# A change to a kernel

A Trainium2 kernel in raw Bass. Each change is traced through the code before it is run; then its result is given, and at the end why.

## The inputs

From the reference program:

~~~python
kernel_name = 'mk_metaformer_d2_conv_nhwc512_r4_e36d92'
~~~

The reference program's inputs, by name, type and shape:

~~~text
x: float32 [8, 32, 64, 128]
L0_conv_w1r: float32 [32, 32, 32, 32]
L0_conv_w1i: float32 [32, 32, 32, 32]
L0_conv_w2r: float32 [32, 32, 32, 32]
L0_conv_w2i: float32 [32, 32, 32, 32]
L1_conv_lin_w: float32 [4, 128, 128]
L1_conv_lin_b: float32 [4, 128]
L1_conv_bn_g: float32 [4, 128]
L1_conv_bn_b: float32 [4, 128]
L1_conv_bn_m: float32 [4, 128]
L1_conv_bn_v: float32 [4, 128]
L1_ffn_Wg: float32 [128, 8]
L1_ffn_bg: float32 [8]
L1_ffn_W1: float32 [8, 128, 512]
L1_ffn_b1: float32 [8, 512]
L1_ffn_W2: float32 [8, 256, 128]
L1_ffn_b2: float32 [8, 128]
~~~

## The kernel

This version passes the check below. Parts that the changes do not touch are left out, as marked.

~~~python
from contextlib import ExitStack
import numpy as np
import concourse.bass as bass
from concourse import mybir
F32 = mybir.dt.float32
F32R = mybir.dt.float32r
BF16 = mybir.dt.bfloat16
I32 = mybir.dt.int32
U32 = mybir.dt.uint32
ALU = mybir.AluOpType
ACT = mybir.ActivationFunctionType
AXX = mybir.AxisListType.X
P = 128
B, H, W, C = 8, 32, 64, 128
# ... lines 15 to 37 left out
NP2 = HP // 2
# ... lines 39 to 85 left out
def build(nc, t, out):
    with ExitStack() as ctx:
# ... lines 88 to 94 left out
        ident = sb("ident", [P, P])
# ... lines 96 to 100 left out
        mixed = spectral_conv(nc, t, sb, pb, sem, x_sb, ident, minus_half, routing, par_rows, s_par)
        routing.allocate(sb)
        with ExitStack() as a:
            weights = synthesis_and_weights(nc, t, sb, pb, sem, ident, minus_half, a, mixed, par_rows, s_par, routing)
            opcode_and_spikes(nc, t, sb, pb, sem, x_sb, ident, minus_half, weights, slots, routing)
        experts(nc, t, sb, pb, sem, x_sb, ident, slots, routing, out)
# ... lines 107 to 122 left out
        self.orders = kept[:, 0:8].rearrange("p a f -> p (a f)").rearrange("p (b h r m) -> p b h r m", b=B, h=HP, r=2)
# ... lines 124 to 164 left out
def spectral_conv(nc, t, sb, pb, sem, x_sb, ident, minus_half, routing, par_rows, s_par):
    coef = nc.dram_tensor("coefficients", [H, L, M // MQ, MQ * RB], F32, kind="Internal").ap()
    mixed = nc.dram_tensor("mixed", [2, L2, P, M // 4 * 16], F32, kind="Internal").ap()
    with ExitStack() as both:
# ... lines 169 to 172 left out
        with ExitStack() as a:
# ... lines 174 to 203 left out
            with nc.Block() as block:
                @block.sync
                def _(sp):
                    sp.dma_start(ident[:, :], t["identity"]).then_inc(s_const, 16)
# ... lines 208 to 264 left out
                def _(pe):
# ... lines 266 to 270 left out
                    for pair in range(B // 2):
                        for k in range(2):
                            g0 = (pair * 2 + k) * G
                            def transposes(g):
                                pe.wait_ge(s_yT, g0 + g + 1)
                                for q in range(G):
                                    ins = nc.tensor.transpose(ps_t[:, g % 2, q * P:(q + 1) * P],
                                                              x_sb[:, (pair * 2 + k) * HP + g * G + q, 0:C], ident[:, :])
# ... lines 279 to 439 left out
def synthesis_and_weights(nc, t, sb, pb, sem, ident, minus_half, keep, mixed, par_rows, s_par, routing):
# ... lines 441 to 444 left out
    einv = sb("einv", [P, 2 * C], at=keep)
    orders = routing.orders.rearrange("p b h r (m j) -> p m r b h j", j=4)
    with ExitStack() as a:
# ... lines 448 to 476 left out
        with nc.Block() as block:
            @block.sync
            def _(sp):
                sp.dma_start(lw[:, :, :], t["L1_conv_lin_w"].rearrange("i d c -> d i c")).then_inc(s_load, 16)
                sp.dma_start(psyn[:, :, :], t["legendre_synthesis"].rearrange("p (m q) -> p m q", m=M)).then_inc(s_psyn, 16)
                sp.dma_start(einv[:, :], t["fourier_inverse"]).then_inc(s_einv, 16)
# ... lines 483 to 527 left out
            def _(pe):
                pe.wait_ge(s_par, 80)
                nc.tensor.transpose(ps_p[:, :], par_rows[:, :], ident[0:20, 0:20]).then_inc(s_pt, 1)
                pe.wait_ge(s_scaled, 1)
                for i in range(4):
                    nc.tensor.transpose(ps_w[:, i * C:(i + 1) * C], lw[:, i, :], ident[:, :])
                for i in range(4):
                    ins = nc.tensor.transpose(ps_b[:, i * C:(i + 1) * C], bpart[:, i, :], ident[:, :])
# ... lines 536 to 547 left out
    return wqkv, wo, bias, ones, einv, s_einv
def opcode_and_spikes(nc, t, sb, pb, sem, x_sb, ident, minus_half, weights, slots, routing):
    wqkv, wo, bias, ones, einv, s_einv = weights
# ... lines 551 to 556 left out
    with ExitStack() as a:
# ... lines 558 to 584 left out
        ps_kv = pb("ps_kv", [P, 2, G * C], at=a)
        ps_o = pb("ps_o", [P, 512], at=a)
        ps_y = pb("ps_y2", [P, 512], at=a)
# ... lines 588 to 593 left out
        before = sb("before", [P, P], BF16, at=a)
# ... lines 595 to 629 left out
        s_ca = sem("c_added")
# ... lines 631 to 669 left out
        s_kvm = sem("e_key_values_masked")
# ... lines 671 to 674 left out
        s_y = sem("e_output_projected")
        s_sgy = sem("e_output_signs")
# ... lines 677 to 688 left out
        def grid_bank(u):
            return (ps_o if u % 2 == 0 else ps_y)[:, :]
        def orders_turned(pe, i, g):
            need(pe, s_chT, (i - 1) * 2 + g + 1)
            for q in range(G):
                ins = nc.tensor.transpose(ps_kv[:, g, q * P:(q + 1) * P],
                                          h_sb[:, g * G + q, 2 * i:2 * i + 2].rearrange("p h r m -> p (h r m)"), ident[:, :])
            ins.then_inc(s_ct, 1)
        def orders_copied(act, i, g):
            act.wait_ge(s_ct, i * 2 + g + 1)
            need(act, s_cg, ((i - 1) * 2 + g) * 2 + 2)
            nc.scalar.activation(hT[:, g, :], ps_kv[:, g, :], ACT.Copy).then_inc(s_chT, 1)
        def grid(pe, i, g):
            pe.wait_ge(s_chT, i * 2 + g + 1)
            for h in range(2):
                u = (i * 2 + g) * 2 + h
                need(pe, s_ca, u - 1)
                for q in range(2):
                    at = (h * 2 + q) * P
                    ins = nc.tensor.matmul(grid_bank(u)[:, q * 2 * C:(q + 1) * 2 * C], hT[:, g, at:at + P], einv[:, :],
                                           start=True, stop=True)
                ins.then_inc(s_cg, 1)
        def grid_added(dve, i):
            for n in range(4):
# ... lines 713 to 715 left out
                nc.vector.tensor_tensor(rows, rows, grid_bank(u).rearrange("p (b j c) -> p b j c", b=2, j=2), ALU.add).then_inc(s_ca, 1)
        def statistics(dve, n):
            finish_statistics(dve, n, grid_rows(dve, n), None)
        def grid_rows(dve, n):
            return RowStatistics(nc, st, tile(n), lambda q: dve.wait_ge(s_ca, n * 4 + 4) if q == 0 else None)
# ... lines 721 to 828 left out
            assert chain.n == START_LINKS, chain.n
        def route_turned_over(dve, v):
            chain = Chain(dve, s_rspot, v * PLACE_LINKS + START_LINKS)
            wide = lambda x: x.unsqueeze(1).broadcast_to([P, NT, PAIRS])
            nc.vector.scalar_tensor_tensor(base[:, 0:1], upto[:, 1, 15 + PAIRS:], float(P), base[:, 0:1], ALU.mult, ALU.add)
            nc.vector.scalar_tensor_tensor(end[:, 0, :], fresh[:, :], float(P), start[:, :], ALU.mult, ALU.add)
            nc.vector.tensor_tensor(back[:, :], opened[:, :], start[:, :], ALU.subtract)
            chain.link(nc.vector.tensor_tensor(place[:, 0], ps_rank[:, 0:NT * PAIRS].rearrange("p (q e) -> p q e", e=PAIRS),
                                               wide(fill[:, :]), ALU.add))
            nc.vector.scalar_tensor_tensor(fill[:, :], fresh[:, :], -float(P), filled[:, :], ALU.mult, ALU.add)
            chain.link(nc.vector.scalar_tensor_tensor(place[:, 1], place[:, 0], 0.0, wide(back[:, :]), ALU.is_lt, ALU.mult))
            assert chain.n + START_LINKS == HALF_LINKS, chain.n
        def route_place(dve, v):
            chain = Chain(dve, s_rspot, v * PLACE_LINKS + HALF_LINKS)
            wide = lambda x: x.unsqueeze(1).broadcast_to([P, NT, PAIRS])
            chain.link(nc.vector.tensor_tensor(place[:, 0], place[:, 0], wide(start[:, :]), ALU.add))
            chain.link(nc.vector.tensor_tensor(place[:, 0], place[:, 0], place[:, 1], ALU.add))
            chain.link(nc.vector.tensor_tensor(place[:, 0], place[:, 0], chosen[:, 0:NT, :], ALU.mult))
            dve.sem_inc(s_ranked, 1)
            nc.vector.tensor_tensor(end[:, 1, :], end[:, 0, :], opened[:, :], ALU.subtract)
            chain.link(nc.vector.tensor_reduce(spot[:, :], place[:, 0], AXX, ALU.add))
            chain.link(nc.vector.scalar_tensor_tensor(end[:, 1, :], fresh[:, :], 0.0, end[:, 1, :], ALU.is_gt, ALU.mult))
            nc.vector.tensor_copy(routing.pos[:, bass.ds(v * NT, NT)], spot[:, :]).then_inc(s_placed, 1)
            chain.link(nc.vector.tensor_tensor(opened[:, :], opened[:, :], end[:, 1, :], ALU.add))
            assert chain.n + HALF_LINKS == PLACE_LINKS, chain.n
        def weights_folded(dve):
            dve.wait_ge(routing.s_raw, 160)
            dve.wait_ge(routing.s_last, 64)
            for k in range(4):
                nc.vector.tensor_tensor(routing.raw[0:C - 1, k], routing.raw[0:C - 1, k], routing.last[:, k], ALU.subtract).then_inc(s_folded, 1)
        def weights_rest(dve):
            for k in range(4):
                dve.wait_ge(s_wh, k + 1)
                nc.vector.tensor_tensor(routing.lower[:, k], routing.raw[:, k], routing.upper[:, k].bitcast(F32), ALU.subtract).then_inc(s_wl, 1)
        def weights_upper(act):
            for k in range(4):
                act.wait_ge(s_folded, k + 1)
                nc.scalar.activation(routing.upper[:, k], routing.raw[:, k], ACT.Copy).then_inc(s_wh, 1)
        def projected(dve, w, b):
            k = w * B + b
            dve.wait_ge(s_sq, k + 1)
            if b < LAST:
                state = ps_q[:, :, 0:3 * C]
                nc.vector.scalar_tensor_tensor(state, sig_q[:, b % 2], 0.0, state, ALU.is_le, ALU.mult).then_inc(s_rq, 1)
            need(dve, s_o, k - B + 1)
            nc.vector.tensor_scalar(spk[:, b], sig_q[:, b % 2], 0.0, None, ALU.max).then_inc(s_spk, 1)
        def masked(dve, w, bp):
            n = w * 4 + bp
            dve.wait_ge(s_kv, n + 1)
            need(dve, s_o, 2 * n - 2)
            for ip in range(2):
                ins = nc.vector.scalar_tensor_tensor(kvm[:, bp % 2, ip], ps_kv[:, ip], float(4 ** bp), mask[:, :], ALU.mult, ALU.mult)
            ins.then_inc(s_kvm, 1)
        def attended(dve, w, b):
            k = w * B + b
            dve.wait_ge(s_sgo, k + 1)
            if b < LAST:
                state = ps_o[:, 0:2 * P]
                nc.vector.scalar_tensor_tensor(state, sig_o[:, b % 2], 0.0, state, ALU.is_le, ALU.mult).then_inc(s_ro, 1)
            need(dve, s_y, k - 1)
            nc.vector.tensor_scalar(so[:, b % 2], sig_o[:, b % 2], 0.0, float(2 ** b), ALU.max, ALU.mult).then_inc(s_so, 1)
        def output(dve, w, b):
            if b < LAST:
                dve.wait_ge(s_sgy, w * B + b + 1)
                state = ps_y[:, 0:2 * C]
                nc.vector.scalar_tensor_tensor(state, sig_y[:, b % 2], 0.0, state, ALU.is_le, ALU.mult).then_inc(s_ryr, 1)
        def add_into(out, lhs, rhs, first):
            return nc.tensor.matmul(out, lhs, rhs, start=first, stop=True, skip_group_check=True)
        def project(pe, w, b):
            k = w * B + b
            if b % 2 == 0:
                pe.wait_ge(s_zT, w * G + b // 2 + 1)
            if b:
                pe.wait_ge(s_rq, w * LAST + b)
            else:
                need(pe, s_sq, k)
            for j in range(2):
                q, dst = 2 * b + j, ps_q[:, j]
                add_into(dst[:, 0:P], wqkv[:, 0:C], zT[:, q, :], b == 0)
                add_into(dst[:, 0:P], bias[:, 0:C], ones[:, b, :], False)
# ... lines 909 to 914 stand in the diff
            for n in range(4):
                b, j = 2 * bp + n // 2, n % 2
                for ip in range(2):
                    rows = slice(64 * ip, 64 * ip + 64)
                    ins = nc.tensor.matmul(ps_kv[:, ip, n * C:(n + 1) * C], spk[rows, b, j, C:2 * C],
                                           spk[rows, b, j, 2 * C:3 * C], start=True, stop=True)
            ins.then_inc(s_kv, 1)
        def attend(pe, w, b):
            pe.wait_ge(s_kvm, w * 4 + b // 2 + 1)
            if b:
                pe.wait_ge(s_ro, w * LAST + b)
            else:
                need(pe, s_sgo, w * B)
            for j in range(2):
                for ip in range(2):
                    n = (b % 2) * 2 + j
                    ins = add_into(ps_o[:, j * P + ip * 64:j * P + ip * 64 + 64],
                                   kvm[:, (b // 2) % 2, ip, n * C:(n + 1) * C],
                                   spk[:, b, j, ip * 64:ip * 64 + 64], b + j + ip == 0)
            ins.then_inc(s_o, 1)
        def project_out(pe, w, b):
            pe.wait_ge(s_so, w * B + b + 1)
            if b:
                pe.wait_ge(s_ryr, w * LAST + b)
            else:
                need(pe, s_sgy, w * B)
            for j in range(2):
                dst = ps_y[:, j * C:(j + 1) * C]
                for n in range(3):
                    add_into(dst, so[:, b % 2, j * P:(j + 1) * P], wo[:, n, :], b + j + n == 0)
                ins = add_into(dst, ones[:, b, :], bias[:, 3 * C:4 * C], False)
            ins.then_inc(s_y, 1)
        def turn(pe, w, g):
            pe.wait_ge(s_z, w * G + g + 1)
            need(pe, s_zT, w * G + g)
            if g == 0:
                need(pe, s_rz, (w - 3) * G + 3)
            for q in range(G):
                ins = nc.tensor.transpose(ps_t[:, 0, q * P:(q + 1) * P], z[:, g * G + q, :], ident[:, :])
            ins.then_inc(s_tr, 1)
        def route_turn(pe, v, g):
            pe.wait_ge(s_ry, v * G + g + 1)
            if g == 0:
                pe.wait_ge(s_zT, min(v + 3, NP2) * G)
                need(pe, s_rz, v * G - 1)
            elif g == 1:
                need(pe, s_ranked, v)
            else:
                pe.wait_ge(s_rz, v * G + g - 1)
            for q in range(G):
                ins = nc.tensor.transpose(ps_t[:, g % 2, q * P:(q + 1) * P], r_y[:, g * G + q, :], ident[:, :])
            ins.then_inc(s_rt, 1)
        def route_logits(pe, v):
            pe.wait_ge(s_rz, v * G + 4)
            for q in range(NT):
                ins = nc.tensor.matmul(ps_log[:, q * E:(q + 1) * E], rT[:, q, :], wg[:, :], start=True, stop=True)
            ins.then_inc(s_lg, 1)
        def route_rank(pe, v):
            pe.wait_ge(s_ch, v + 1)
            nc.tensor.matmul(ps_rank, before[:, :], chosen[:, :, :].rearrange("p q e -> p (q e)"), start=True, stop=False)
            for d in range(1, NT + 1):
                ins = nc.tensor.matmul(ps_rank[:, d * PAIRS:], every[:, :],
                                       chosen[:, 0:NT + 1 - d, :].rearrange("p q e -> p (q e)"), start=False, stop=(d == NT))
            ins.then_inc(s_rk, 1)
        def scatter(pool, w, q0, q1):
            if q0 == 0:
                pool.wait_ge(s_placed, w + 1)
                pool.wait_ge(s_paid, w + 1)
                if w == 0:
                    pool.wait_ge(routing.s_clear, 16 * 4)
            for q in range(q0, q1):
                routing.scatter(nc, slots, x_sb, w, q)
        def add_output(pool, w, b):
            pool.wait_ge(s_sy, w * B + b + 1)
            rows = xv[:, b, w, :, :]
            nc.gpsimd.tensor_tensor(rows, rows, sy[:, b % 2], ALU.add).then_inc(s_x, 1)
        def gap_of(pool, v):
            pool.wait_ge(s_ch, v + 1)
            nc.gpsimd.tensor_tensor(gap[:, :], top[:, 1], top[:, 0], ALU.subtract).then_inc(s_gap, 1)
        SHARE_LINKS, POWER_LINKS = 5, 3
# ... lines 995 to 1083 left out
        def sign_attended(act, w, b):
# ... lines 1085 to 1087 left out
            nc.scalar.activation(sig_o[:, b % 2], ps_o[:, 0:2 * P], ACT.Sign, bias=under_one[:, 0:1], scale=2.0 ** (1 - b)).then_inc(s_sgo, 1)
        def sign_output(act, w, b):
# ... lines 1090 to 1093 left out
            nc.scalar.activation(sig_y[:, b % 2], ps_y[:, 0:2 * C], ACT.Sign, bias=under_one[:, 0:1], scale=2.0 ** -b).then_inc(s_sgy, 1)
# ... lines 1095 to 1099 left out
        with nc.Block() as block:
# ... lines 1101 to 1277 left out
                        u_rows(act, n, 0, 10)
                    if b == 0 and r >= 1:
                        exponential(act, r - 1)
                    if b == 1 and n < NP2:
                        u_rows(act, n, 10, NT)
                        x_rows(act, n, 0, 4)
                    if b == 2 and n < NP2:
                        x_rows(act, n, 4, 13)
                    if b == 3 and n < NP2:
                        x_rows(act, n, 13, NT)
                    if b == 3 and r >= 0:
                        route_rows(act, r, 0)
                    if b == 4 and r >= 0:
                        route_rows(act, r, 1)
                        route_major(act, r, 0)
                        route_rows(act, r, 2)
                        route_major(act, r, 1)
                    if b == 5 and r >= 0:
                        route_rows(act, r, 3)
                        route_major(act, r, 2)
                        route_major(act, r, 3)
                    if b == 6 and n < NP2:
                        z_rows(act, n, 0)
                        z_rows(act, n, 1)
                    if b == LAST and n < NP2:
                        z_rows(act, n, 2)
                        major(act, n, 0)
                        z_rows(act, n, 3)
                for i in range(NP2 + 1):
                    for b in range(B):
                        k = (i - 1) * B + b
                        if k >= 0:
                            sign_attended(act, i - 1, b)
                        if k >= 1:
                            sign_output(act, *divmod(k - 1, B))
                        if i < NP2:
                            sign_projected(act, i, b)
                        if k >= 1:
                            spike_output(act, *divmod(k - 1, B))
                        behind(i, b)
                sign_output(act, NP2 - 1, LAST)
                spike_output(act, NP2 - 1, LAST)
                exponential(act, NP2 - 2)
                for g in range(G):
                    route_rows(act, NP2 - 1, g)
                for g in range(G):
                    route_major(act, NP2 - 1, g)
                weights_upper(act)
                exponential(act, NP2 - 1)
            @block.tensor
            def _(pe):
                pe.wait_ge(s_einv, 16)
                for i in range(NP2):
                    for g in range(2):
                        orders_turned(pe, i, g)
                    for g in range(2):
                        grid(pe, i, g)
                pe.wait_ge(s_set, 1)
                turn(pe, 0, 0)
                def beside(i, b):
                    n, r = i + 1, i - 2
                    if b == 0 and r >= 1:
                        route_rank(pe, r - 1)
                    if b in (0, 1, 2) and i < NP2:
                        turn(pe, i, b + 1)
                    if b in (4, 5) and r >= 0:
                        route_turn(pe, r, 2 * b - 8)
                        route_turn(pe, r, 2 * b - 7)
                    if b == 6 and r >= 0:
                        route_logits(pe, r)
                    if b == LAST and n < NP2:
                        turn(pe, n, 0)
                for i in range(NP2 + 1):
                    for b in range(B):
                        k = (i - 1) * B + b
                        if k == 0:
                            pe.wait_ge(s_ca, 4 * NP2)
                        if k >= 0:
                            attend(pe, i - 1, b)
                        if k >= 1:
                            project_out(pe, *divmod(k - 1, B))
                        if i < NP2:
                            project(pe, i, b)
                        if b in (1, 3) and i:
# ... lines 1362 to 1367 stand in the diff
                for g in range(G):
                    route_turn(pe, NP2 - 1, g)
                route_logits(pe, NP2 - 1)
                route_rank(pe, NP2 - 1)
def experts(nc, t, sb, pb, sem, x_sb, ident, slots, routing, out):
    STEPS, SLOTS, RES = 3 * G, 3, 6
    TURNS = SLOT_TILES // STEPS
    SPARE = SLOT_TILES - USED_TILES
    out_rows = out.rearrange("b h w c -> (b h w) c")
    slot_rows = slots.rearrange("(g q p) c -> p g q c", q=G, p=P)
    with ExitStack() as a:
        upper_w, lower_w = routing.upper, routing.lower
        raw, bp = routing.raw, routing.bias
        table = sb("table", [1, SLOT_TILES, 2], I32, at=a)
        pay = sb("pay", [P, SLOTS, G, XW], at=a)
        index = sb("index", [P, SLOTS, G], U32, at=a)
        u = sb("u_rows", [P, SLOTS, G * P], at=a)
        uTh = sb("uTh", [P, SLOTS, G * P], F32R, at=a)
        uTl = sb("uTl", [P, SLOTS, G * P], F32R, at=a)
        sil = sb("sil", [P, 2, 2, DFF], at=a)
        act_rows = sb("act_rows", [P, 2, 2, DFF], at=a)
        aT = sb("aT", [P, 2, 2 * DFF], at=a)
        part = sb("part", [P, G, C], at=a)
        res = sb("res", [P, RES, C], at=a)
        ps_h = pb("ps_h", [P, 2, 2, 2 * DFF], at=a)
        ps_a = pb("ps_a", [P, 2 * DFF], at=a)
        ps_u = pb("ps_u", [P, G * P], at=a)
        ps_y = pb("ps_y3", [P, 2, 512], at=a)
        s_ones = sem("f_ones_set")
        s_table = sem("f_table_loaded")
        s_in = [sem(f"slot_rows_{k}") for k in range(SLOTS)]
        s_beat = sem("f_beat")
        s_prep = sem("slot_normalised")
        s_turn = sem("slot_transposed")
        s_uh = sem("slot_upper")
        s_ul = sem("slot_rest")
        s_h = sem("slot_hidden")
        s_sil = sem("slot_silu")
        s_act = sem("slot_gated")
        s_at = sem("slot_gated_transposed")
        s_ac = sem("slot_gated_copied")
        s_y = sem("slot_expert_out")
        s_bias_a = sem("slot_first_bias_added")
        s_bias_b = sem("slot_second_bias_added")
        s_part = sem("slot_first_added")
        s_o = sem("slot_result")
        s_out = [sem(f"result_scattered_{k}") for k in range(RES)]
        def need(eng, s, value):
            if not isinstance(value, int) or value > 0:
                eng.wait_ge(s, value)
        def one(at):
            return slice(at, at + 1) if isinstance(at, int) else bass.ds(at, 1)
        with nc.Block() as block:
            @block.sync
            def _(sp):
                def load(i, m):
                    g = i * SLOTS + m
                    need(sp, s_o, (g - 2) * G)
                    sp.dma_start(pay[:, m:m + 1], slot_rows[:, one(g)]).then_inc(s_in[m], 16)
                sp.wait_ge(routing.s_sc, NTILES * 16)
                sp.dma_start(table[:, :, :], slots.rearrange("(t p) c -> p t c", p=P)[0:1, :, OFFA:OFFB + 1].bitcast(I32))\
                    .then_inc(s_table, 16)
                for m in range(SLOTS):
                    load(0, m)
                with sp.Fori(1, TURNS) as i:
                    for m in range(SLOTS):
                        load(i, m)
                for k in range(RES):
                    sp.wait_ge(s_out[k], (USED_TILES - k + RES - 1) // RES * 16)
            @block.gpsimd
            def _(pool):
                def prepare(i, m):
                    g = i * SLOTS + m
                    pool.wait_ge(s_in[m], i * 16 + 16)
                    need(pool, s_turn, g - 2)
                    for q in range(G):
                        n = (m - SLOTS) * G + q
                        need(pool, s_out[n % RES], (i * (STEPS // RES) + n // RES + 1) * 16)
                    pool.sem_inc(s_beat, 1)
                    for q in range(G):
# ... lines 1448 to 1471 left out
            def _(dve):
# ... lines 1473 to 1495 left out
                def first_part(i, m):
# ... lines 1497 to 1499 left out
                    nc.vector.scalar_tensor_tensor(part[:, m % G, :], ps_y[:, k, 0:C], row[:, WA:WA + 1], part[:, m % G, :],
                                                   ALU.mult, ALU.add).then_inc(s_part, 1)
                def result(i, m):
# ... lines 1503 to 1505 left out
                    nc.vector.scalar_tensor_tensor(res[:, m % RES, :], ps_y[:, k, C:2 * C], row[:, WB:WB + 1], part[:, m % G, :],
# ... lines 1507 to 1562 left out
            def _(pe):
                def transposes(i, m):
# ... lines 1565 to 1567 left out
                    for q in range(G):
                        ins = nc.tensor.transpose(ps_u[:, q * P:(q + 1) * P], u[:, m, q * P:(q + 1) * P], ident[:, :])
# ... lines 1570 to 1586 left out
                def turn_gated(n, k):
                    pe.wait_ge(s_act, n + 1)
                    need(pe, s_ac, n)
                    for h in range(4):
                        ins = nc.tensor.transpose(ps_a[:, h * P:(h + 1) * P], act_rows[:, k, h // 2, (h % 2) * P:(h % 2 + 1) * P],
                                                  ident[:, :])
                    ins.then_inc(s_at, 1)
                def expert_out(n, k, at):
                    pe.wait_ge(s_ac, n + 1)
                    need(pe, s_o, n - 1)
                    for e in range(2):
                        dst, col = ps_y[:, k, e * C:(e + 1) * C], bass.ds(at[e], C)
# ... lines 1599 to 1658 left out
~~~

## The check

Each version is built for the chip and then run in the instruction-level simulator with its race detector on. The run must end, and the outputs must be finite and agree with the reference within bounds. A version can fail by a data race, a semaphore race, a deadlock, NaN or inf, wrong values, a read of memory that it has not written, or a refusal by the build. The simulator fills memory that was never written with NaN and refuses most reads of bytes that still belong to an earlier tile.

## Change 1, to the kernel above

~~~diff
--- before.py
+++ after.py
@@ -909,6 +909,11 @@
                 add_into(dst[:, P:3 * P], zT[:, q, :], wqkv[:, C:3 * C], False)
                 ins = add_into(dst[:, P:3 * P], ones[:, b, :], bias[:, C:3 * C], False)
             ins.then_inc(s_qkv, 1)
+        def keep_busy(pe, w, b):
+            if w == 0 and b == 0:
+                pe.wait_ge(s_ca, 4 * NP2)
+            for n in range(2 if w == 0 else 1):
+                nc.tensor.matmul((ps_o if n else ps_y)[:, 256:512], ident[:, :], einv[:, :], start=True, stop=True)
         def key_values(pe, w, bp):
             pe.wait_ge(s_spk, w * B + 2 * bp + 2)
             need(pe, s_kvm, w * 4 + bp)
@@ -1362,6 +1367,8 @@
                             key_values(pe, i - 1, b // 2 + 2)
                         if b in (5, 7) and i < NP2:
                             key_values(pe, i, b // 2 - 2)
+                        if i < NP2:
+                            keep_busy(pe, i, b)
                         beside(i, b)
                 project_out(pe, NP2 - 1, LAST)
                 route_rank(pe, NP2 - 2)
~~~

### Trace

1. Hunk 1 adds `keep_busy(pe, w, b)`. It waits on `s_ca` once, at w = 0, b = 0. It then issues one or two matmuls from `ident` and `einv` into columns 256:512 of `ps_y` (n = 0) and, only for w = 0, of `ps_o` (n = 1), with `start=True`. It increments no semaphore. Hunk 2 calls it in the tensor loop after `project` and `key_values` and before `beside`, when `i < NP2`.

2. Operands. `ident` is [128, 128]. `einv` is `[P, 2 * C]`, so 256 columns and 256 fp32 outputs. `ps_o` and `ps_y` are `[P, 512]` fp32, which is 2,048 bytes or one bank each, and 256:512 is in bounds. Who writes `einv` first? The sync DMA does, and the queue begins with `pe.wait_ge(s_einv, 16)`. `ident` is already used by `orders_turned`. The operands are legal and written.

3. Can the early wait on `s_ca` hang? The batch has 8 images of 32×64 pixels, 2,048 rows or 16 tiles each, so HP = 16 and NP2 = 8, giving a wait for 32. The last grid call has u = 31 and already needs `s_ca` ≥ 30. `grid_added` adds four per call, and its final two adds need only grid matmuls already issued. No later product of the tensor queue is needed within that printed loop. Its omitted lines 713-715 are not guessed at. No hang shows.

4. First trips, i = 0. `k = b - 8` is negative, so neither `attend` nor `project_out` runs. After `s_ca` = 32 the vector additions have finished with both banks. The two matmuls per b touch idle banks. At i = 1, b = 0, `attend(0, 0)` starts `ps_o` with `b + j + ip == 0`. The `ps_o` half is harmless, since n = 1 never occurs for w ≥ 1.

5. At i = 1, b = 0, `k` = 0, so `project_out` has not run and `ps_y` is still idle. At i = 1, b = 1, `project_out(0, 0)` writes `ps_y[:, 0:256]` and ends with `.then_inc(s_y, 1)`. ScalarE's `sign_output(0, 0)` then reads `ps_y[:, 0:2 * C]` and increments `s_sgy`. VectorE's `output(0, 0)` reads and writes the same columns and increments `s_ryr`.

6. Does anything hold `keep_busy(1, 1)` until those are done? Between it and `project_out(0, 0)` on the tensor queue stands `project(1, 1)`, which waits for `s_rq` ≥ 1·7 + 1 = 8. That follows `sign_projected(1, 0)`, which ScalarE issues at b = 0, before `sign_output(0, 0)`. `key_values(0, 2)` waits for `s_spk` ≥ 6 and `s_kvm` ≥ 2, both from pass 0. None is `s_sgy` or `s_ryr`. The wait `pe.wait_ge(s_ryr, ...)` comes only in the next `project_out`, after the filler matmul.

7. Columns 256:512 and 0:256 are disjoint, so do they matter to each other? `ps_y` is one bank and the matmul writes all four quadrants. The Trainium skill's PSUM page states that a TensorE write against a ScalarE or VectorE access on one bank × quadrant collides even at disjoint columns, and the chip does not arbitrate. This is an unordered PSUM bank conflict, against both the sign read and the state update.

8. Middle trip, i = 4, b = 3: `project_out(3, 2)` is followed by `project(4, 3)`, whose wait is `s_rq` ≥ 31, then `key_values(3, 3)`, then the filler. Again there is no wait on `s_sgy` or `s_ryr`. Last trip with filler, i = 7, b = 7: `project_out(6, 6)` precedes it, with the same gap. At i = 8 no filler runs.

9. Second question: the written bits. `project_out` passes `start` only at `b + j + n == 0`. For b ≥ 1 it adds onto state kept in `ps_y[:, 0:256]`. The filler's `start=True` clears the bits of the whole bank on every quadrant, by the same page. At i = 1, b = 2, `project_out(0, 1)` then overwrites with its first write to each half, and the membrane state from b = 0 is lost. This happens on every schedule and gives finite, wrong spikes in passes 0 to 6.

10. Weighing. Space, operands and the hang question close. Two faults remain, both from i = 1. The bank conflict at `keep_busy(1, 1)` arises from missing order, and a race detector would meet it during the run. The lost state is certain, but it shows when outputs are compared at the end. The forecast is a PSUM bank conflict first, with wrong values as the alternative if disjoint columns are tolerated.

Verdict before the run: it fails with a data race (chance of passing: 3 in 100).

### Result

The version failed with a data race.

~~~text
PsumBankConflict: PSUM bank conflict (core 0): PE WRITE(ps_y2) and the earlier Activation READ(ps_y2) both use PSUM bank 5, partitions 0-31, and nothing orders them: the earlier instruction is Activation instruction #260 and engine PE is only synchronized with Activation instructions through #247.
Prior Instruction I-5482 : ACT Activation wait:S[e_output_projected]>=1 out=[dt.bfloat16@sig_y_set:[[512, 128], [1, 256]]] in=[dt.float32@ps_y2_set:[[512, 128], [1, 256]], dt.float32@under_one_set:[[1, 128], [1, 1]], 1, 0] func=ActivationFunctionType.Sign  update:S[e_output_signs]++1
Current Instruction I-7308 :  PE Matmult out=[dt.float32@ps_y2_set+256:[[512, 128], [1, 256]]] in=[dt.float32@einv_set:[[256, 128], [1, 256]], dt.float32@ident_set:[[128, 128], [1, 128]]] start_tensor_calc=True stop_tensor_calc=True tile_size=(128, 128) tile_position=(0, 0) 
~~~

## Trying a fix

Steps 5 to 7 found the conflict: PE's Matmult I-7308 on `ps_y2_set+256` meets the earlier Activation I-5482, instruction #260, with PE synchronized only through #247. Step 9's bit clearing also needs a cure. The later product belongs behind `project_out`'s waits and before `s_y`, without `start=True`; elsewhere extra waits would be needed.

~~~diff
--- before.py
+++ after.py
@@ -913,5 +913,5 @@
             if w == 0 and b == 0:
                 pe.wait_ge(s_ca, 4 * NP2)
-            for n in range(2 if w == 0 else 1):
+            for n in range(2):
                 nc.tensor.matmul((ps_o if n else ps_y)[:, 256:512], ident[:, :], einv[:, :], start=True, stop=True)
         def key_values(pe, w, bp):
@@ -944,4 +944,6 @@
             else:
                 need(pe, s_sgy, w * B)
+            if w < NP2 - 1:
+                add_into(ps_y[:, 256:512], ident[:, :], einv[:, :], False)
             for j in range(2):
                 dst = ps_y[:, j * C:(j + 1) * C]
@@ -1368,5 +1370,5 @@
                         if b in (5, 7) and i < NP2:
                             key_values(pe, i, b // 2 - 2)
-                        if i < NP2:
+                        if i == 0:
                             keep_busy(pe, i, b)
                         beside(i, b)
~~~

The 56 later products now share the waits of the real `ps_y` writes and precede the `s_y` increment, so the sign read and state update are ordered on both sides. `start=False` leaves the bits of columns 0:256 alone; columns 256:512 hold finite sums that no printed line reads in this phase. Trip 0 keeps both idle banks. No count or tile changes. The remaining risk is a hidden user of those columns in left-out lines. Chance of passing: 90 in 100.

The patched version passed the check.

The pass confirms the order and the written bits together. Each filler from w = 0 on in `project_out` stands behind that pass's own waits and before its `s_y` increment, so the patch cures the fault and adds no wait. It gives up the filler's place behind `project` and `key_values`: trip 1 has none at b = 0, and trip 8 gains one there. No hunk was tested alone, nor the patched version on a chip.

## Why change 1 failed

The deciding rule is bank-level exclusion. It is in the message and on the Trainium skill's PSUM page: disjoint columns of one bank × quadrant still collide.

Before the change, `project_out` was the only TensorE writer of `ps_y` in this phase, and from its second call on it stood behind `s_sgy` or `s_ryr`. VectorE's `output` writes the bank too, and those two waits order `project_out` after it and after the sign read.

A chip could be affected too: where the two accesses overlap in time, the PSUM page gives a collision error and wrong data.

The trace in hindsight. Steps 6 and 7 decided it, and both hold. The result settles the missing order against the ScalarE read; the conflict with VectorE's state update was not reported. Step 3 drew no conclusion from the left-out lines of `grid_added`; the run got past that wait.

Step 9's second fault, `start=True` clearing the bits under the kept `ps_y` state, follows from the PSUM page, but its wrong values were not run. The patched version does not have it: its `start=True` fillers end before the first `attend` and `project_out`, and its later ones pass `start` as False through `add_into`.

To carry over. When a filler matmul is added into spare columns of a live PSUM bank, check that a wait orders it after each other engine's earlier access to that bank in the quadrants it writes, that it ends before the next such access is released, and that its `start=True` does not clear the bits of a sum still being accumulated there.
